# A change to a kernel

A Trainium2 kernel in Tile for eight cores. Each change is traced through the code before it is run; then its result is given, and at the end why.

## The inputs

From the reference program:

~~~python
kernel_name = 'mk_conv_seq_d2_conv_nhwc384_r2_1a9451'
~~~

The reference program's inputs, by name, type and shape, before any split over the cores:

~~~text
x: bfloat16 [8, 32, 32, 192]
L0_conv_w1: bfloat16 [32, 17, 8, 24, 24, 2]
L0_conv_b1: bfloat16 [32, 17, 8, 24, 2]
L0_conv_norm1_w: bfloat16 [192]
L0_conv_norm1_b: bfloat16 [192]
L0_conv_norm2_w: bfloat16 [192]
L0_conv_norm2_b: bfloat16 [192]
L0_conv_mlp_w1: bfloat16 [192, 768]
L0_conv_mlp_b1: bfloat16 [768]
L0_conv_mlp_w2: bfloat16 [768, 192]
L0_conv_mlp_b2: bfloat16 [192]
L1_conv_norm1_scale: bfloat16 [192]
L1_conv_norm1_bias: bfloat16 [192]
L1_conv_Wu: bfloat16 [192, 192]
L1_conv_bu: bfloat16 [192]
L1_conv_Wg: bfloat16 [192, 192]
L1_conv_bg: bfloat16 [192]
L1_conv_A: bfloat16 [192, 192]
L1_conv_norm2_scale: bfloat16 [192]
L1_conv_norm2_bias: bfloat16 [192]
L1_conv_mlp_w1: bfloat16 [192, 768]
L1_conv_mlp_b1: bfloat16 [768]
L1_conv_mlp_w2: bfloat16 [768, 192]
L1_conv_mlp_b2: bfloat16 [192]
~~~

## The kernel

This version passes the check below.

~~~python
import numpy as np
import ml_dtypes
from concourse import mybir, bass
from concourse.corewise_einops import SameChip
from concourse.libnrt import PhysicalAddress, get_dma_mask_from_physical, logical_to_physical_core_id
ACT = mybir.ActivationFunctionType
ALU = mybir.AluOpType
BF = mybir.dt.bfloat16
F32 = mybir.dt.float32
GROUPS = [list(range(8))]
def input_shard_spec():
    core = ("core_a", "core_b", "hbm")
    return {
        "x": (core, None, None, None),
        "L0_conv_w1": (core, None, None, None, None, None),
        "L0_conv_b1": (core, None, None, None, None),
    }
def _constants():
    sp = np.arange(1024)
    y, x = sp // 32, sp % 32
    hh, wf = np.meshgrid(np.arange(32), np.arange(17), indexing="ij")
    theta = 2 * np.pi * (hh[..., None] * y + wf[..., None] * x) / 32.0
    cos, sin = np.cos(theta), np.sin(theta)
    fwd = np.zeros((128, 4, 2, 8, 2, 2, 17))
    low = np.arange(512).reshape(128, 4)
    for par in range(2):
        for c, m in ((0, cos / 32), (1, -sin / 32)):
            for s in range(8):
                for hp in range(2):
                    h = 4 * s + 2 * hp + par
                    fwd[:, :, par, s, c, hp, :] = np.transpose(m[h][:, low], (1, 2, 0))
    fwd = fwd.reshape(128, 4, 2, 544)
    cw = np.zeros(640)
    cw[:544] = np.tile(np.where((np.arange(17) == 0) | (np.arange(17) == 16), 1.0, 2.0), 32)
    cw = np.ascontiguousarray(cw.reshape(5, 128).T).astype(np.float32)
    b = ml_dtypes.bfloat16
    return fwd.astype(b), cw, np.eye(128).astype(b)
def kernel(tc, ins, outs):
    nc = tc.nc
    out = outs[0]
    fwd_np, cw_np, id_np = _constants()
    fwd_d = nc.inline_tensor(fwd_np, "c_fwd")
    cw_d = nc.inline_tensor(cw_np, "c_cw")
    id_d = nc.inline_tensor(id_np, "c_id")
    w1d, b1d = ins["L0_conv_w1"], ins["L0_conv_b1"]
    import contextlib
    with contextlib.ExitStack() as st:
        cp = st.enter_context(tc.sbuf_pool(name="const", bufs=1))
        st_b = contextlib.ExitStack()
        bp_ = st_b.enter_context(tc.sbuf_pool(name="spec", bufs=1))
        ps = st_b.enter_context(tc.psum_pool(name="ps", bufs=6))
        def psum(name, shape=(128, 512), dtype=F32):
            return ps.tile(list(shape), dtype, name=name, tag="ps")
        def psum2(name, shape=(128, 512), dtype=F32):
            return ps.tile(list(shape), dtype, name=name, tag="ps2", bufs=2)
        rx = cp.tile([128, 2, 8, 3, 68], BF, name="rx")
        y1 = cp.tile([128, 2, 2, 8, 68], BF, name="y1")
        og = cp.tile([128, 8, 4, 384], BF, name="og")
        cc = st.enter_context(tc.collective(replica_groups=GROUPS, shared_outs=[rx[:], y1[:], og[:]], sems=10))
        sem = cc.sems
        def peers(arm):
            me = arm.logical % 8
            base = arm.logical - me
            for r in range(8):
                phys = logical_to_physical_core_id(base + r, arm.node_id_4)
                pa = PhysicalAddress.from_phys(phys, node_id=arm.node_id_4)
                yield r, pa, SameChip((phys ^ arm.pa.phys) & 7).queues
        def all_to_all(dst_of, src_of, s, acquire):
            for arm in tc.SwitchCoreId([mybir.EngineType.Pool], n=128):
                me = arm.logical % 8
                tr = [bass.RemoteDMATransfer(dma_engine_mask=q, src=src_of(r),
                                             dst=bass.Dst(dst_of(me), rid=pa.rid, pnc=pa.pnc, write_sem=s.sem))
                      for r, pa, q in peers(arm)]
                cc.remote_dma_fused(tr)
            cc.wait_inc(s, 16, acquire=acquire, expected_ns=2000)
        x_sb = cp.tile([128, 2, 4, 192], BF, name="x_sb")
        fwd = bp_.tile([128, 4, 2, 544], BF, name="fwd")
        cw = cp.tile([128, 5], F32, name="cw")
        rown = cp.tile([4, 128], BF, name="rown")
        ident = cp.tile([128, 128], BF, name="ident")
        zero = cp.tile([128, 512], BF, name="zero")
        eps5 = cp.tile([128, 1], F32, name="eps5")
        dummy = cp.tile([128, 1], F32, name="dummy")
        mhalf = cp.tile([128, 2], F32, name="mhalf")
        inv = cp.tile([128, 2, 5, 4, 128], BF, name="inv")
        rows = cp.tile([6, 192], BF, name="rows")
        brow = cp.tile([97, 1920], BF, name="brow")
        b2 = cp.tile([128, 2, 192], BF, name="b2")
        ma = cp.tile([128, 320], BF, name="ma")
        mb = cp.tile([128, 448], BF, name="mb")
        coln = cp.tile([128, 4], F32, name="coln")
        dcb = cp.tile([128, 2], F32, name="dcb")
        mv0 = cp.tile([128, 4, 2, 2], F32, name="mv0")
        s60 = cp.tile([128, 4, 2, 6], F32, name="s60")
        sd0 = cp.tile([128, 4, 2], F32, name="sd0")
        rs0 = cp.tile([128, 4, 2], F32, name="rs0")
        nm0 = cp.tile([128, 4, 2], F32, name="nm0")
        xs0 = bp_.tile([128, 2, 4, 192], BF, name="xs0")
        sd = bp_.tile([128, 2, 4, 8, 32], BF, name="sd")
        nbz = cp.tile([96, 3, 2, 97], BF, name="nbz")
        xTs = [cp.tile([97, 2, 256], BF, name=f"xT{q}") for q in range(4)]
        bdw = [bp_.tile([128, 68, 4, 32, 2], BF, name=f"bdw{h}") for h in range(2)]
        flat = [t[:].rearrange("p f j o c -> p (f j o c)").bitcast(F32) for t in bdw]
        NZ = 17 * 128
        def warm(n):
            for _ in range(n):
                wp = psum2("wp")
                nc.tensor.matmul(wp[:], lhsT=zero[:, 0:128], rhs=zero[:], start=True, stop=True)
        def clear(eng, h, lo, n):
            if eng is nc.scalar:
                eng.copy(flat[h][:, lo:lo + n], zero[:, 0:2].bitcast(F32).broadcast_to([128, n]))
            else:
                eng.memset(flat[h][:, lo:lo + n], 0.0)
        def load_w(h):
            for j in range(4):
                nc.sync.dma_start(out=bdw[h][32 * j:32 * j + 24, :, j, 0:24, :].rearrange("i f o c -> i f (o c)"),
                                  in_=w1d[:, :, 4 * h + j].rearrange("h w i o c -> i (h w) (o c)"))
                nc.sync.dma_start(out=bdw[h][32 * j + 24:32 * j + 25, :, j, 0:24, :].rearrange("i f o c -> i f (o c)"),
                                  in_=b1d[:, :, 4 * h + j].rearrange("h w o c -> (h w) (o c)").unsqueeze(0))
        def load96(name, n):
            w = cp.tile([96, 2, n], BF, name=f"r_{name}")
            nc.sync.dma_start(out=w[:], in_=ins[name].rearrange("(c p) n -> p c n", c=2))
            return w
        def load_w2(l):
            w2 = cp.tile([128, 6, 192], BF, name=f"w2{l}")
            nc.sync.dma_start(out=w2[:], in_=ins[f"L{l}_conv_mlp_w2"].rearrange("(p k) c -> p k c", p=128))
            return w2
        xin = ins["x"].rearrange("b (T yl) x c -> (b T) (yl x c)", T=2).rearrange("T (p r) -> p T r", p=128)
        ET = mybir.EngineType
        nc.gpsimd.memset(mhalf[:], -0.5)
        for q in range(2):
            clear(nc.gpsimd, 0, q * NZ, NZ)
        for q in range(3):
            clear(nc.gpsimd, 1, q * NZ, NZ)
        nc.gpsimd.memset(nbz[:], 0.0)
        for q in range(4):
            nc.gpsimd.memset(xTs[q][96:97, 0], 1.0)
        with tc.manual_schedule(engines={ET.DVE, ET.Activation, ET.SP}):
            nc.scalar.dma_start(out=x_sb[:, 1].rearrange("p t c -> p (t c)"), in_=xin[:, 1])
            nc.sync.dma_start(out=x_sb[:, 0].rearrange("p t c -> p (t c)"), in_=xin[:, 0])
            nc.scalar.dma_start(out=fwd[:, 2:4], in_=fwd_d[:, 2:4])
            nc.sync.dma_start(out=fwd[:, 0:2], in_=fwd_d[:, 0:2])
            nc.vector.memset(eps5[:], 1e-5)
            nc.vector.memset(zero[:], 0.0)
            nc.vector.memset(rown[:], 0.0)
            nc.vector.memset(rown[0:2].rearrange("r (j i) -> r j i", j=4)[:, :, 24:25], 1.0)
            for k, v in enumerate(("L0_conv_norm1_w", "L0_conv_norm1_b")):
                nc.sync.dma_start(out=rown[2 * k:2 * k + 2].rearrange("r (j i) -> r j i", j=4)[:, :, 0:24],
                                  in_=ins[v].rearrange("(h j i) -> h j i", h=2, j=4))
            nc.sync.dma_start(out=ident[:], in_=id_d[:])
            nc.sync.dma_start(out=cw[:], in_=cw_d[:])
            nc.scalar.activation(dummy[:], eps5[:], ACT.Sqrt)
            warm(18)
            nc.vector.memset(sd[:].rearrange("p a t b i -> p (a t b) i")[:, :, 24:32], 0.0)
            nc.vector.memset(sd[0:1, :, 0, :, 24:25], 32.0)
            clear(nc.vector, 0, 2 * NZ, NZ * 3 // 4)
            clear(nc.scalar, 0, 2 * NZ + NZ * 3 // 4, NZ // 4)
            for k in range(2):
                clear(nc.scalar, 0, 3 * NZ + k * NZ // 2, NZ // 2)
            load_w(0)
            def st0(tl):
                for T in range(2):
                    nc.vector.bn_stats(s60[:, tl, T], x_sb[:, T, tl])
                for T in range(2):
                    nc.vector.bn_aggr(mv0[:, tl, T], s60[:, tl, T])
            def rstd0(tls):
                nc.vector.reciprocal(rs0[:, tls], sd0[:, tls])
                nc.vector.scalar_tensor_tensor(out=nm0[:, tls], in0=mv0[:, tls, :, 0], scalar=-1.0, in1=rs0[:, tls],
                                               op0=ALU.mult, op1=ALU.mult)
            def apply0(tl):
                nc.scalar.activation(xs0[:, 1, tl], x_sb[:, 1, tl], ACT.Identity, scale=rs0[:, tl, 1:2], bias=nm0[:, tl, 1:2])
                nc.vector.tensor_scalar(out=xs0[:, 0, tl], in0=x_sb[:, 0, tl], scalar1=mv0[:, tl, 0, 0:1],
                                        scalar2=rs0[:, tl, 0:1], op0=ALU.subtract, op1=ALU.mult)
            def radix0(tl):
                for a, op in ((0, ALU.add), (1, ALU.subtract)):
                    nc.vector.tensor_tensor(out=sd[:, a, tl, :, 0:24],
                                            in0=xs0[:, 0, tl].rearrange("p (b i) -> p b i", b=8),
                                            in1=xs0[:, 1, tl].rearrange("p (b i) -> p b i", b=8), op=op)
            lo, hi = slice(0, 2), slice(2, 4)
            st0(0)
            st0(1)
            nc.scalar.activation(sd0[:, lo], mv0[:, lo, :, 1], ACT.Sqrt, bias=eps5[:])
            st0(2)
            rstd0(lo)
            apply0(0)
            apply0(1)
            radix0(0)
            st0(3)
            nc.scalar.activation(sd0[:, hi], mv0[:, hi, :, 1], ACT.Sqrt, bias=eps5[:])
            radix0(1)
            rstd0(hi)
            apply0(2)
            apply0(3)
            radix0(2)
            radix0(3)
            for k in range(4):
                clear(nc.scalar, 1, 3 * NZ + k * NZ // 4, NZ // 4)
            tpn = psum2("tpn", (128, 4), BF)
            nc.tensor.transpose(tpn[:], rown[:], ident[0:4, 0:4])
            nc.vector.tensor_copy(out=coln[:], in_=tpn[:])
            nc.vector.tensor_scalar(out=dcb[:], in0=coln[:, 2:4], scalar1=32.0, scalar2=None, op0=ALU.mult)
            for k, v in enumerate(("L0_conv_norm2_w", "L0_conv_norm2_b", "L1_conv_norm1_scale", "L1_conv_norm1_bias",
                                   "L1_conv_norm2_scale", "L1_conv_norm2_bias")):
                nc.sync.dma_start(out=rows[k:k + 1], in_=ins[v][:].unsqueeze(0))
            for l in range(2):
                nc.sync.dma_start(out=b2[:, l], in_=ins[f"L{l}_conv_mlp_b2"][:].unsqueeze(0).broadcast_to([128, 192]))
            load_w(1)
            o = 0
            boff = {}
            for v in ("L0_conv_mlp_b1", "L1_conv_bu", "L1_conv_bg", "L1_conv_mlp_b1"):
                n = ins[v].shape[0]
                nc.sync.dma_start(out=brow[96:97, o:o + n], in_=ins[v][:].unsqueeze(0))
                boff[v] = o
                o += n
            raw10 = load96("L0_conv_mlp_w1", 768)
            w20 = load_w2(0)
            rawg, rawu = load96("L1_conv_Wg", 192), load96("L1_conv_Wu", 192)
            A = ins["L1_conv_A"]
            nc.sync.dma_start(out=ma[:, 0:192], in_=A[0:128])
            nc.sync.dma_start(out=mb[0:64, 0:192], in_=A[128:192])
            nc.sync.dma_start(out=mb[64:128, 256:448], in_=A[128:192])
        tx = bp_.tile([128, 2, 8, 2, 4, 17], BF, name="tx")
        for h in range(2):
            for par in range(2):
                pf = [psum("pf") for _ in range(2)]
                for tl in range(4):
                    for c in range(2):
                        nc.tensor.matmul(pf[c][:, 0:272], lhsT=sd[:, par, tl, 4 * h:4 * h + 4, :].rearrange("p b i -> p (b i)"),
                                         rhs=fwd[:, tl, par].rearrange("p (s c f) -> p c s f", s=8, c=2)[:, c], start=(tl == 0), stop=(tl == 3))
                g = coln[:, h:h + 1]
                for c in range(2):
                    src = pf[c][:, 0:272].rearrange("p (s q w) -> p s q w", s=8, q=2)
                    dst = tx[:, h, :, c, par::2, :]
                    if c == 0:
                        nc.scalar.activation(dst, src, ACT.Copy, scale=g)
                    else:
                        nc.vector.tensor_scalar(out=dst, in0=src, scalar1=g, scalar2=None, op0=ALU.mult)
                    if c == 0 and par == 0:
                        nc.vector.tensor_scalar(out=tx[:, h, 0, 0, 0, 0:1], in0=pf[c][:, 0:1], scalar1=g,
                                                scalar2=dcb[:, h:h + 1], op0=ALU.mult, op1=ALU.add)
            all_to_all(lambda r: rx[:, h, r, 1:3].rearrange("p c f -> p (c f)"),
                       lambda r: tx[:, h, r].rearrange("p c q w -> p (c q w)"), sem[h], [rx[:, h]])
        ty = bp_.tile([128, 2, 2, 8, 2, 34], BF, name="ty")
        o1 = cp.tile([128, 2, 5, 2, 4, 24], BF, name="o1")
        cols = cp.tile([96, 2, 6], F32, name="cols")
        xb = cp.tile([128, 2, 4, 192], F32, name="xb")
        def neg(h):
            nc.vector.tensor_scalar(out=rx[:, h, :, 0, :], in0=rx[:, h, :, 2, :], scalar1=-1.0, scalar2=None, op0=ALU.mult)
        def mix(h, par):
            for hp in range(2):
                pm = psum("pm")
                pv = pm[:, 0:272].rearrange("p (w c b) -> p w c b", w=17, c=2)
                for w in range(17):
                    f = (2 * hp + par) * 17 + w
                    wt = bdw[h][:, f].rearrange("p j o c -> p (j o) c")
                    nc.tensor.matmul(pv[:, w], lhsT=wt[:, :, 0], rhs=rx[:, h, :, 1:3, f].rearrange("p b c -> p c b"),
                                     start=True, stop=False)
                    nc.tensor.matmul(pv[:, w], lhsT=wt[:, :, 1], rhs=rx[:, h, :, 0:2, f].rearrange("p b c -> p c b"),
                                     start=False, stop=True)
                src = pm[:, 0:272].rearrange("p (w c b) -> p b c w", w=17, c=2)
                dst = ty[:, h, par, :, :, 17 * hp:17 * hp + 17]
                if hp == 0:
                    nc.scalar.activation(dst, src, ACT.Relu)
                else:
                    nc.vector.tensor_scalar(out=dst, in0=src, scalar1=0.0, scalar2=None, op0=ALU.max)
            all_to_all(lambda r: y1[:, h, par, r], lambda r: ty[:, h, par, r].rearrange("p c f -> p (c f)"),
                       sem[2 + 2 * h + par], [y1[:, h, par]])
        def turn(h, par):
            tp = psum("tpo", (128, 5, 128), BF)
            for kt in range(5):
                n = 128 if kt < 4 else 32
                nc.tensor.transpose(tp[0:n, kt], y1[:, h, par].rearrange("p r f -> p (r f)")[:, 128 * kt:128 * kt + n], ident[:])
            for n, ks in ((128, slice(0, 4)), (32, slice(4, 5))):
                src = tp[0:n, ks].rearrange("p k (j o) -> p k j o", j=4)[:, :, :, 0:24]
                dst = o1[0:n, par, ks, h]
                if par == 0:
                    nc.vector.tensor_copy(out=dst, in_=src)
                else:
                    nc.scalar.copy(dst, src)
        class Fold:
            def __init__(self, raw, n, l, bias, spread=False):
                self.a = raw, n, l, bias, spread
                self.f = cp.tile([97, 2, 320 if spread else n], BF, name=f"f_{bias}")
            def scale(self):
                raw, n, l, bias, spread = self.a
                f = self.f
                src = [raw[:, c] if spread else raw[:, c].rearrange("i (p k) -> i k p", k=6) for c in range(2)]
                dst = [f[0:96, c, 0:n] if spread else f[0:96, c].rearrange("i (k p) -> i k p", k=6) for c in range(2)]
                nc.scalar.activation(dst[0], src[0], ACT.Copy, scale=cols[:, 0, 2 * l:2 * l + 1])
                nc.vector.tensor_scalar(out=dst[1], in0=src[1], scalar1=cols[:, 1, 2 * l:2 * l + 1], scalar2=None, op0=ALU.mult)
            def shift(self, psum):
                raw, n, l, bias, spread = self.a
                f = self.f
                step = min(n, 384)
                for o in range(0, n, step):
                    pb = psum("pb")
                    for c in range(2):
                        nc.tensor.matmul(pb[0:97, 0:step], lhsT=nbz[:, l, c], rhs=raw[:, c, o:o + step], start=(c == 0), stop=(c == 1))
                    dst, src = f[96:97, 0, o:o + step], pb[96:97, 0:step]
                    add = brow[96:97, boff[bias] + o:boff[bias] + o + step]
                    if not spread:
                        dst = f[96:97, 0].rearrange("i (k p) -> i k p", k=6)[:, :, o // 6:(o + step) // 6]
                        src, add = (v.rearrange("i (p k) -> i k p", k=6) for v in (src, add))
                    nc.vector.tensor_tensor(out=dst, in0=src, in1=add, op=ALU.add)
                if spread:
                    nc.gpsimd.memset(f[:, :, 192:256], 0.0)
                    nc.vector.tensor_copy(out=f[:, 0, 256:320], in_=f[:, 0, 128:192])
                    nc.vector.tensor_copy(out=f[0:96, 1, 256:320], in_=f[0:96, 1, 128:192])
        raw11 = cp.tile([96, 2, 768], BF, name="raw11")
        w21 = cp.tile([128, 6, 192], BF, name="w21")
        fold10 = Fold(raw10, 768, 0, "L0_conv_mlp_b1")
        foldg = Fold(rawg, 192, 1, "L1_conv_bg", True)
        foldu = Fold(rawu, 192, 1, "L1_conv_bu", True)
        fold11 = Fold(raw11, 768, 2, "L1_conv_mlp_b1")
        f10, fg, fu, f11 = fold10.f, foldg.f, foldu.f, fold11.f
        with tc.manual_schedule(engines={ET.PE, ET.DVE, ET.Activation}):
            for c in range(2):
                tpc = psum2("tpc", (96, 6), BF)
                nc.tensor.transpose(tpc[:], rows[:, 96 * c:96 * c + 96], ident[0:6, 0:6])
                nc.vector.tensor_copy(out=cols[:, c], in_=tpc[:])
                nc.vector.tensor_copy(out=nbz[:, :, c, 96], in_=tpc[:, 1::2])
            for par in range(2):
                for kt in range(5):
                    n = 128 if kt < 4 else 32
                    tp = psum("tpi", (128, 4, 128), BF)
                    for tl in range(4):
                        nc.tensor.transpose(tp[0:n, tl], fwd[:, tl, par, 128 * kt:128 * kt + n], ident[:])
                    if kt % 2 == 0:
                        nc.scalar.activation(inv[0:n, par, kt], tp[0:n], ACT.Copy, scale=cw[0:n, kt:kt + 1])
                    else:
                        nc.vector.tensor_scalar(out=inv[0:n, par, kt], in0=tp[0:n], scalar1=cw[0:n, kt:kt + 1], scalar2=None, op0=ALU.mult)
            neg(0)
            mix(0, 0)
            for T in range(2):
                nc.vector.tensor_tensor(out=xb[:, T], in0=x_sb[:, T], in1=b2[:, 0:1].broadcast_to([128, 4, 192]), op=ALU.add)
            mix(0, 1)
            neg(1)
            mix(1, 0)
            turn(0, 0)
            fold10.scale()
            mix(1, 1)
            nc.vector.memset(raw11[0:1, 0, 0:2], 0.0)
            nc.vector.memset(w21[0:1, 0, 0:2], 0.0)
            turn(0, 1)
            fold10.shift(psum2)
            turn(1, 0)
            warm(2)
            turn(1, 1)
        nc.sync.dma_start(out=raw11[:], in_=ins["L1_conv_mlp_w1"].rearrange("(c p) n -> p c n", c=2))
        nc.sync.dma_start(out=w21[:], in_=ins["L1_conv_mlp_w2"].rearrange("(p k) c -> p k c", p=128))
        st_b.close()
        wk = st.enter_context(tc.sbuf_pool(name="work", bufs=1))
        pq = st.enter_context(tc.psum_pool(name="pq", bufs=2))
        def work(name, q, shape, dtype=BF, bufs=1):
            return wk.tile(shape, dtype, name=name, tag=f"{name}{q}", bufs=bufs)
        nc.vector.memset(ma[:, 192:256], 0.0)
        nc.vector.memset(mb[0:64, 192:448], 0.0)
        nc.vector.memset(mb[64:128, 0:192], 0.0)
        nc.vector.tensor_copy(out=ma[:, 256:320], in_=ma[:, 128:192])
        nc.vector.tensor_copy(out=mb[64:128, 192:256], in_=mb[64:128, 384:448])
        def psq(name, q, shape=(128, 512), dtype=F32):
            return pq.tile(list(shape), dtype, name=name, tag=f"ps{q}")
        def norm_T(q, src, eps):
            mv = work("mv", q, [128, 2, 2], F32)
            for t in range(2):
                s6 = work("s6", q, [128, 6], F32, bufs=2)
                nc.vector.bn_stats(s6[:], src[:, t])
                nc.vector.bn_aggr(mv[:, t], s6[:])
            ve = work("ve", q, [128, 2], F32)
            nc.vector.tensor_scalar(out=ve[:], in0=mv[:, :, 1], scalar1=eps, scalar2=None, op0=ALU.add)
            rs = work("rs", q, [128, 2], F32)
            nc.gpsimd.tensor_tensor(out=rs[:], in0=ve[:], in1=mhalf[:], op=ALU.pow)
            xh = work("xh", q, [128, 2, 192], BF)
            nm = work("nm", q, [128, 1], F32)
            nc.vector.scalar_tensor_tensor(out=nm[:], in0=mv[:, 1, 0:1], scalar=-1.0, in1=rs[:, 1:2], op0=ALU.mult, op1=ALU.mult)
            nc.scalar.activation(xh[:, 1], src[:, 1], ACT.Identity, scale=rs[:, 1:2], bias=nm[:])
            nc.vector.tensor_scalar(out=xh[:, 0], in0=src[:, 0], scalar1=mv[:, 0, 0:1], scalar2=rs[:, 0:1],
                                    op0=ALU.subtract, op1=ALU.mult)
            tp = psq("tpx", q, (96, 2, 256), BF)
            for t in range(2):
                for c in range(2):
                    nc.tensor.transpose(tp[:, c, 128 * t:128 * t + 128], xh[:, t, 96 * c:96 * c + 96], ident[:])
            nc.scalar.copy(xTs[q][0:96], tp[:])
            return xTs[q]
        def mlp(q, xT, f, w2, func):
            hid = work("hid", q, [128, 6, 256], BF, bufs=2)
            for kk in range(3):
                ph = psq("ph", q)
                for k in (2 * kk, 2 * kk + 1):
                    ks = slice(128 * k, 128 * k + 128)
                    d = ph[:, 256 * (k % 2):256 * (k % 2) + 256]
                    nc.tensor.matmul(d, lhsT=f[0:97, 0, ks], rhs=xT[0:97, 0], start=True, stop=False)
                    nc.tensor.matmul(d, lhsT=f[0:96, 1, ks], rhs=xT[0:96, 1], start=False, stop=True)
                nc.scalar.activation(hid[:, 2 * kk:2 * kk + 2].rearrange("p k n -> p (k n)"), ph[:], func)
            po = psq("po", q)
            for t in range(2):
                for k in range(6):
                    nc.tensor.matmul(po[:, 192 * t:192 * t + 192], lhsT=hid[:, k, 128 * t:128 * t + 128], rhs=w2[:, k],
                                     start=(k == 0), stop=(k == 5))
            return po[:, 0:384].rearrange("p (t c) -> p t c", t=2)
        def proj(q, f, xT):
            dst = psq("pj", q)
            for c, n in ((0, 97), (1, 96)):
                nc.tensor.matmul(dst[:, 0:256], lhsT=f[0:n, c, 0:128], rhs=xT[0:n, c], start=(c == 0), stop=(c == 1))
            for i, (t, c, n) in enumerate(((0, 0, 97), (0, 1, 96), (1, 0, 97), (1, 1, 96))):
                nc.tensor.matmul(dst[:, 256:384], lhsT=f[0:n, c, 128 + 64 * t:256 + 64 * t], rhs=xT[0:n, c, 128 * t:128 * t + 128],
                                 start=(i == 0), stop=(i == 3))
            return dst[:, 0:384]
        def mat_a(q, src):
            dst = psq("pa", q)
            nc.tensor.matmul(dst[:, 0:256], lhsT=ma[:, 0:128], rhs=src[:, 0:256], start=True, stop=False)
            nc.tensor.matmul(dst[:, 0:128], lhsT=mb[:, 0:128], rhs=src[:, 256:384], start=False, stop=False)
            nc.tensor.matmul(dst[:, 128:256], lhsT=mb[:, 256:384], rhs=src[:, 256:384], start=False, stop=True)
            nc.tensor.matmul(dst[:, 256:384], lhsT=mb[:, 128:256], rhs=src[:, 256:384], start=True, stop=False)
            nc.tensor.matmul(dst[:, 256:384], lhsT=ma[:, 128:256], rhs=src[:, 0:128], start=False, stop=False)
            nc.tensor.matmul(dst[:, 256:384], lhsT=ma[:, 192:320], rhs=src[:, 128:256], start=False, stop=True)
            return dst[:, 0:384]
        xs = [work("xs", q, [128, 2, 192], F32) for q in range(4)]
        x1 = [work("x1", q, [128, 2, 192], F32) for q in range(4)]
        hs, x2, xr2, xT2 = [None] * 4, [None] * 4, [None] * 4, [None] * 4
        for pair in range(2):
            for t in range(2):
                q = 2 * pair + t
                pe = psq("pe", q)
                for par in range(2):
                    for kt in range(5):
                        n = 128 if kt < 4 else 32
                        nc.tensor.matmul(pe[:, 192 * par:192 * par + 192], lhsT=inv[0:n, par, kt, 2 * pair + t],
                                         rhs=o1[0:n, par, kt].rearrange("p h j o -> p (h j o)"), start=(kt == 0), stop=(kt == 4))
                ev = work("ev", q, [128, 192], F32)
                nc.scalar.copy(ev[:], pe[:, 0:192])
                for T, op in ((0, ALU.add), (1, ALU.subtract)):
                    nc.vector.tensor_tensor(out=xs[2 * pair + T][:, t], in0=ev[:], in1=pe[:, 192:384], op=op)
        def chain(q):
            pair, T = q // 2, q % 2
            xT = norm_T(q, xs[q], 1e-5)
            xr = work("xr", q, [128, 2, 192], F32)
            nc.gpsimd.tensor_tensor(out=xr[:], in0=xs[q][:], in1=xb[:, T, 2 * pair:2 * pair + 2], op=ALU.add)
            yield
            po = mlp(q, xT, f10, w20, ACT.Gelu)
            nc.vector.tensor_tensor(out=x1[q][:], in0=po, in1=xr[:], op=ALU.add)
            yield
            xT = norm_T(q, x1[q], 1e-6)
            yield
            pg = proj(q, fg, xT)
            pu = proj(q, fu, xT)
            th = work("th", q, [128, 384])
            nc.scalar.activation(th[:], pg, ACT.Tanh, scale=0.5)
            u = work("u", q, [128, 384])
            nc.scalar.copy(u[:], pu)
            gt = work("gt", q, [128, 384])
            nc.vector.tensor_scalar(out=gt[:], in0=th[:], scalar1=0.5, scalar2=0.5, op0=ALU.mult, op1=ALU.add)
            gu = work("gu", q, [128, 384])
            nc.vector.tensor_tensor(out=gu[:], in0=gt[:], in1=u[:], op=ALU.mult)
            v = work("v", q, [128, 384])
            nc.vector.tensor_tensor(out=v[:], in0=u[:], in1=gu[:], op=ALU.subtract)
            h = v
            yield
            for step in range(7):
                pa = mat_a(q, h)
                he = work("he", q, [128, 384])
                nc.scalar.copy(he[:], pa)
                hm = work("hm", q, [128, 384])
                nc.vector.tensor_tensor(out=hm[:], in0=he[:], in1=gt[:], op=ALU.mult)
                h = work("h", q, [128, 384], BF, bufs=2)
                eng = nc.gpsimd if (q + step) % 3 == 0 else nc.vector
                eng.tensor_tensor(out=h[:], in0=hm[:], in1=v[:], op=ALU.add)
                yield
            tp = psq("tph", q, (128, 2, 192), BF)
            for t in range(2):
                nc.tensor.transpose(tp[:, t, 0:128], h[:, 128 * t:128 * t + 128], ident[:])
            nc.tensor.transpose(tp[:, :, 128:192], h[:, 256:384], ident[:])
            x2 = work("x2", q, [128, 2, 192], F32)
            nc.vector.tensor_tensor(out=x2[:], in0=tp[:], in1=x1[q][:], op=ALU.add)
            xT = norm_T(q, x2, 1e-6)
            xr2 = work("xr2", q, [128, 2, 192], F32)
            nc.gpsimd.tensor_tensor(out=xr2[:], in0=x2[:], in1=b2[:, 1:2].broadcast_to([128, 2, 192]), op=ALU.add)
            yield
            po = mlp(q, xT, f11, w21, ACT.Gelu_apprx_tanh)
            ot = work("ot", q, [128, 2, 192])
            nc.vector.tensor_tensor(out=ot[:], in0=po, in1=xr2[:], op=ALU.add)
            send(q, ot)
            yield
        ov = out.rearrange("b y x c -> b (y x) c").rearrange("b (T p q t) c -> b p q T (t c)", T=2, p=128, q=2)
        def send(q, ot):
            s = sem[6 + q]
            otf = ot[:].rearrange("p t c -> p (t c)")
            for arm in tc.SwitchCoreId([mybir.EngineType.Pool, mybir.EngineType.SP], n=128):
                me = arm.logical % 8
                if me != 0:
                    _, pa, _ = next(peers(arm))
                    mask = get_dma_mask_from_physical(arm.pa.phys, pa.phys)
                    cc.remote_dma_fused([bass.RemoteDMATransfer(
                        dma_engine_mask=mask, src=otf, dst=bass.Dst(og[:, me, q], rid=pa.rid, pnc=pa.pnc, write_sem=s.sem))])
                else:
                    tot = 0
                    for r, pa, _ in peers(arm):
                        if r:
                            tot += bin(get_dma_mask_from_physical(pa.phys, arm.pa.phys)).count("1")
                    nc.sync.dma_start(out=ov[0, :, q // 2, q % 2], in_=otf)
                    cc.wait_inc(s, tot, acquire=[og[:, :, q]])
                    for r in range(1, 8):
                        nc.sync.dma_start(out=ov[r, :, q // 2, q % 2], in_=og[:, r, q])
        chains = [chain(q) for q in range(4)]
        for stage in range(13):
            if stage in (2, 6):
                for k, f in enumerate((foldg, foldu) if stage == 2 else (fold11,)):
                    f.scale()
                    f.shift(lambda n: psq(n, k))
            for c in chains:
                next(c)
~~~

## The check

Each version is built for the chip and then run in the instruction-level simulator with its race detector on. The run must end, and the outputs must be finite and agree with the reference within bounds. A version can fail by a data race, a semaphore race, a deadlock, NaN or inf, wrong values, a read of memory that it has not written, or a refusal by the build. The simulator fills memory that was never written with NaN and refuses most reads of bytes that still belong to an earlier tile. Tile gives a tile its slot at its first write; tiles of one tag take their slots in the order in which the code first writes them, while other ready work may be reordered; a deadlock over slots is found when the kernel is built. The race detector takes semaphore waits and drains, with what follows from them, as order. Queue order serves between TensorE's matmuls and transposes, except in the row-tile case below; on another engine it does not order a compute instruction's write after an earlier compute instruction's read, whatever the distance. It also counts as data races, when nothing orders them, two engines on one PSUM bank and 32-partition quadrant, reads included; two matmuls from different row tiles of one tiling mode into one bank and quadrant; and two Pool instructions in which different Q7 cores both read or both write the same 16 partitions, the cores being counted from each operand's start partition. A wait on an engine's compute instruction covers its earlier compute instructions. Most reads of SBUF or PSUM bytes last written under another tensor's name are refused, padding included.

## Change 1, to the kernel above

~~~diff
--- before.py
+++ after.py
@@ -48,11 +48,11 @@
         cp = st.enter_context(tc.sbuf_pool(name="const", bufs=1))
         st_b = contextlib.ExitStack()
         bp_ = st_b.enter_context(tc.sbuf_pool(name="spec", bufs=1))
-        ps = st_b.enter_context(tc.psum_pool(name="ps", bufs=6))
+        ps = st_b.enter_context(tc.psum_pool(name="ps", bufs=7))
         def psum(name, shape=(128, 512), dtype=F32):
             return ps.tile(list(shape), dtype, name=name, tag="ps")
         def psum2(name, shape=(128, 512), dtype=F32):
-            return ps.tile(list(shape), dtype, name=name, tag="ps2", bufs=2)
+            return ps.tile(list(shape), dtype, name=name, tag="ps2", bufs=1)
         rx = cp.tile([128, 2, 8, 3, 68], BF, name="rx")
         y1 = cp.tile([128, 2, 2, 8, 68], BF, name="y1")
         og = cp.tile([128, 8, 4, 384], BF, name="og")
@@ -96,6 +96,7 @@
         rs0 = cp.tile([128, 4, 2], F32, name="rs0")
         nm0 = cp.tile([128, 4, 2], F32, name="nm0")
         xs0 = bp_.tile([128, 2, 4, 192], BF, name="xs0")
+        tx = bp_.tile([128, 2, 8, 2, 4, 17], BF, name="tx")
         sd = bp_.tile([128, 2, 4, 8, 32], BF, name="sd")
         nbz = cp.tile([96, 3, 2, 97], BF, name="nbz")
         xTs = [cp.tile([97, 2, 256], BF, name=f"xT{q}") for q in range(4)]
@@ -132,10 +133,11 @@
             clear(nc.gpsimd, 0, q * NZ, NZ)
         for q in range(3):
             clear(nc.gpsimd, 1, q * NZ, NZ)
+        clear(nc.gpsimd, 1, 3 * NZ, NZ // 2)
         nc.gpsimd.memset(nbz[:], 0.0)
         for q in range(4):
             nc.gpsimd.memset(xTs[q][96:97, 0], 1.0)
-        with tc.manual_schedule(engines={ET.DVE, ET.Activation, ET.SP}):
+        with tc.manual_schedule(engines={ET.DVE, ET.Activation, ET.SP, ET.PE}):
             nc.scalar.dma_start(out=x_sb[:, 1].rearrange("p t c -> p (t c)"), in_=xin[:, 1])
             nc.sync.dma_start(out=x_sb[:, 0].rearrange("p t c -> p (t c)"), in_=xin[:, 0])
             nc.scalar.dma_start(out=fwd[:, 2:4], in_=fwd_d[:, 2:4])
@@ -193,18 +195,38 @@
             apply0(3)
             radix0(2)
             radix0(3)
-            for k in range(4):
-                clear(nc.scalar, 1, 3 * NZ + k * NZ // 4, NZ // 4)
             tpn = psum2("tpn", (128, 4), BF)
             nc.tensor.transpose(tpn[:], rown[:], ident[0:4, 0:4])
             nc.vector.tensor_copy(out=coln[:], in_=tpn[:])
             nc.vector.tensor_scalar(out=dcb[:], in0=coln[:, 2:4], scalar1=32.0, scalar2=None, op0=ALU.mult)
+            for k in range(2):
+                clear(nc.scalar, 1, 3 * NZ + NZ // 2 + k * NZ // 4, NZ // 4)
+            pf = {}
+            for tl in range(4):
+                for h in range(2):
+                    for par in range(2):
+                        for c in range(2):
+                            if tl == 0:
+                                pf[h, par, c] = psum("pf")
+                            nc.tensor.matmul(pf[h, par, c][:, 0:272], lhsT=sd[:, par, tl, 4 * h:4 * h + 4, :].rearrange("p b i -> p (b i)"),
+                                             rhs=fwd[:, tl, par].rearrange("p (s c f) -> p c s f", s=8, c=2)[:, c], start=(tl == 0), stop=(tl == 3))
+            for h in range(2):
+                g = coln[:, h:h + 1]
+                for par in range(2):
+                    for c in range(2):
+                        src = pf[h, par, c][:, 0:272].rearrange("p (s q w) -> p s q w", s=8, q=2)
+                        dst = tx[:, h, :, c, par::2, :]
+                        if c == 0:
+                            nc.scalar.activation(dst, src, ACT.Copy, scale=g)
+                        else:
+                            nc.vector.tensor_scalar(out=dst, in0=src, scalar1=g, scalar2=None, op0=ALU.mult)
+                nc.scalar.activation(tx[:, h, 0, 0, 0, 0:1], pf[h, 0, 0][:, 0:1], ACT.Identity, scale=g, bias=dcb[:, h:h + 1])
+            load_w(1)
             for k, v in enumerate(("L0_conv_norm2_w", "L0_conv_norm2_b", "L1_conv_norm1_scale", "L1_conv_norm1_bias",
                                    "L1_conv_norm2_scale", "L1_conv_norm2_bias")):
                 nc.sync.dma_start(out=rows[k:k + 1], in_=ins[v][:].unsqueeze(0))
             for l in range(2):
                 nc.sync.dma_start(out=b2[:, l], in_=ins[f"L{l}_conv_mlp_b2"][:].unsqueeze(0).broadcast_to([128, 192]))
-            load_w(1)
             o = 0
             boff = {}
             for v in ("L0_conv_mlp_b1", "L1_conv_bu", "L1_conv_bg", "L1_conv_mlp_b1"):
@@ -219,25 +241,7 @@
             nc.sync.dma_start(out=ma[:, 0:192], in_=A[0:128])
             nc.sync.dma_start(out=mb[0:64, 0:192], in_=A[128:192])
             nc.sync.dma_start(out=mb[64:128, 256:448], in_=A[128:192])
-        tx = bp_.tile([128, 2, 8, 2, 4, 17], BF, name="tx")
         for h in range(2):
-            for par in range(2):
-                pf = [psum("pf") for _ in range(2)]
-                for tl in range(4):
-                    for c in range(2):
-                        nc.tensor.matmul(pf[c][:, 0:272], lhsT=sd[:, par, tl, 4 * h:4 * h + 4, :].rearrange("p b i -> p (b i)"),
-                                         rhs=fwd[:, tl, par].rearrange("p (s c f) -> p c s f", s=8, c=2)[:, c], start=(tl == 0), stop=(tl == 3))
-                g = coln[:, h:h + 1]
-                for c in range(2):
-                    src = pf[c][:, 0:272].rearrange("p (s q w) -> p s q w", s=8, q=2)
-                    dst = tx[:, h, :, c, par::2, :]
-                    if c == 0:
-                        nc.scalar.activation(dst, src, ACT.Copy, scale=g)
-                    else:
-                        nc.vector.tensor_scalar(out=dst, in0=src, scalar1=g, scalar2=None, op0=ALU.mult)
-                    if c == 0 and par == 0:
-                        nc.vector.tensor_scalar(out=tx[:, h, 0, 0, 0, 0:1], in0=pf[c][:, 0:1], scalar1=g,
-                                                scalar2=dcb[:, h:h + 1], op0=ALU.mult, op1=ALU.add)
             all_to_all(lambda r: rx[:, h, r, 1:3].rearrange("p c f -> p (c f)"),
                        lambda r: tx[:, h, r].rearrange("p c q w -> p (c q w)"), sem[h], [rx[:, h]])
         ty = bp_.tile([128, 2, 2, 8, 2, 34], BF, name="ty")
@@ -314,11 +318,6 @@
         fold11 = Fold(raw11, 768, 2, "L1_conv_mlp_b1")
         f10, fg, fu, f11 = fold10.f, foldg.f, foldu.f, fold11.f
         with tc.manual_schedule(engines={ET.PE, ET.DVE, ET.Activation}):
-            for c in range(2):
-                tpc = psum2("tpc", (96, 6), BF)
-                nc.tensor.transpose(tpc[:], rows[:, 96 * c:96 * c + 96], ident[0:6, 0:6])
-                nc.vector.tensor_copy(out=cols[:, c], in_=tpc[:])
-                nc.vector.tensor_copy(out=nbz[:, :, c, 96], in_=tpc[:, 1::2])
             for par in range(2):
                 for kt in range(5):
                     n = 128 if kt < 4 else 32
@@ -331,20 +330,27 @@
                         nc.vector.tensor_scalar(out=inv[0:n, par, kt], in0=tp[0:n], scalar1=cw[0:n, kt:kt + 1], scalar2=None, op0=ALU.mult)
             neg(0)
             mix(0, 0)
-            for T in range(2):
-                nc.vector.tensor_tensor(out=xb[:, T], in0=x_sb[:, T], in1=b2[:, 0:1].broadcast_to([128, 4, 192]), op=ALU.add)
             mix(0, 1)
             neg(1)
             mix(1, 0)
+            for c in range(2):
+                tpc = psum2("tpc", (96, 6), BF)
+                nc.tensor.transpose(tpc[:], rows[:, 96 * c:96 * c + 96], ident[0:6, 0:6])
+                nc.vector.tensor_copy(out=cols[:, c], in_=tpc[:])
+                nc.vector.tensor_copy(out=nbz[:, :, c, 96], in_=tpc[:, 1::2])
             turn(0, 0)
+            for T in range(2):
+                nc.vector.tensor_tensor(out=xb[:, T], in0=x_sb[:, T], in1=b2[:, 0:1].broadcast_to([128, 4, 192]), op=ALU.add)
             fold10.scale()
             mix(1, 1)
             nc.vector.memset(raw11[0:1, 0, 0:2], 0.0)
             nc.vector.memset(w21[0:1, 0, 0:2], 0.0)
             turn(0, 1)
+            warm(1)
             fold10.shift(psum2)
+            warm(1)
             turn(1, 0)
-            warm(2)
+            warm(1)
             turn(1, 1)
         nc.sync.dma_start(out=raw11[:], in_=ins["L1_conv_mlp_w1"].rearrange("(c p) n -> p c n", c=2))
         nc.sync.dma_start(out=w21[:], in_=ins["L1_conv_mlp_w2"].rearrange("(p k) c -> p k c", p=128))
~~~

### Trace

1. The diff, hunk by hunk.
   - Pool `ps`: default `bufs` 6 to 7; tag `ps2` goes from 2 to 1.
   - `tx` is allocated earlier in `spec`, same shape.
   - Pool clears half of the last quarter of `flat[1]`.
   - The first `manual_schedule` now includes `ET.PE`.
   - The Activation clears of `flat[1]` shrink to two and come after `tpn`.
   - The forward transform moves into the block: a dict `pf` of PSUM tiles with `tl` outermost, then evacuation into `tx`. The DC fix moves from Vector to Activation.
   - `load_w(1)` moves before the `rows` and `b2` loads.
   - The old transform is removed; `all_to_all` stays.
   - The `tpc` transposes and the `xb` adds move later, and `warm` calls are spread around `fold10.shift`.

2. PSUM space. Each tile of `psum` is `(128, 512)` in F32: 512 × 4 = 2048 bytes, one bank. The Trainium skill's PSUM page gives 8 banks per partition. Tag `ps` takes 7 and `ps2` takes 1, so the sum is 8. The pool fits exactly, as 6 + 2 did. `st_b.close()` still precedes `pq`, so the second phase is unaffected.

3. `clear` ranges of `flat[1]`. `NZ` = 17 × 128 = 2176 words. A partition of `bdw` has 68 × 4 × 32 × 2 = 17408 bf16, which is 8704 words = 4 `NZ`. Pool covers 0 to 6528, then 6528 to 7616. Activation covers 7616 to 8160 and 8160 to 8704. Every word is covered once, with no overlap. `load_w(1)` follows the clears in the code, so the tracked write-after-write dependence orders the DMAs after them.

4. `tx` early. Its bytes per partition are 2 × 8 × 2 × 4 × 17 × 2 = 4352, as before, so the pool total does not change. The c = 0 and c = 1 writes with `par::2` for both `par` cover all of it before the sends read it.

5. The DC fix. `nc.scalar.activation(tx[:, h, 0, 0, 0, 0:1], pf[h, 0, 0][:, 0:1], ACT.Identity, scale=g, bias=dcb[:, h:h + 1])` computes `g * x + dcb`, the same formula as the removed Vector line. Scale and bias as `[128,1]` operands are allowed by the Trainium skill's ScalarE page, and PSUM input is readable there. It overwrites an element that the earlier Activation copy wrote; the dependence is tracked. It also keeps `pf[h, 0, 0]` live until this line.

6. Tag `ps2` with one slot. `warm(18)` writes 18 tiles nobody reads, each released after its own matmul, so they rotate through one slot. `tpn` follows, is read by `tensor_copy` into `coln`, and is released. In the second block each `tpc` is read by two Vector copies before the next `tpc` transpose needs the slot, and those copies stand before it in code order. The two `pb` tiles of `fold10.shift` are each consumed by a `tensor_tensor` inside their own loop trip. None of these needs two slots at once.

7. Tag `ps` in the moved transform: how many `pf` tiles are live together? At `tl == 0` the loops run `h` in 2, `par` in 2, `c` in 2, and each trip executes `pf[h, par, c] = psum("pf")`. That is 2 × 2 × 2 = 8 tiles, all with tag `ps`. By hand:
   - (0,0,0) takes slot 0, (0,0,1) slot 1, (0,1,0) slot 2, (0,1,1) slot 3.
   - (1,0,0) takes slot 4, (1,0,1) slot 5, (1,1,0) slot 6.
   - (1,1,1) is the eighth, and `bufs=7` leaves no free slot.

8. Can an earlier tile be released before the eighth's first matmul? Slot 0 comes free only after every accessor of `pf[0,0,0]`: the matmuls at `tl` = 1, 2, 3, the Activation copy into `tx`, and the DC line. In the code the `tl = 1` matmul of `pf[0,0,0]` comes after the `tl = 0` matmul of `pf[1,1,1]`. The same holds for the other six: each has three more matmuls at later `tl`. At that point zero of the seven tiles have had their last matmul.

9. Could PE run the `tl = 1` to `3` matmuls of the first tile ahead? They need no new slot. However, the block is now `manual_schedule(engines={ET.DVE, ET.Activation, ET.SP, ET.PE})`, so the PE stream keeps the order written. The matmul of `pf[1,1,1]` heads the PE queue and waits for a slot, while the matmuls that would lead to a release stand behind it. The cycle closes: eighth matmul waits for the release of an older `pf`, the release waits for that tile's evacuation, the evacuation waits for its `tl = 3` matmul, and that matmul stands behind the eighth. The free `ps2` bank cannot help, since it belongs to another tag.

10. In the old code `pf = [psum("pf") for _ in range(2)]` with `tl` inside held only two tiles per `(h, par)`, with evacuation before the next pair was needed for reuse. With six slots that never exhausted the tag; the new nest removes this property.

11. Remaining places. `rows` is loaded before the `tpc` transposes by DMA and read under its own name. `cols` is written by the `tpc` copies before `fold10.scale()` reads it. `nbz` column 96 is written before `fold10.shift`, after the Pool memset of `nbz`. `xb` is written before `chain` reads it, with `b2` loaded earlier. `turn` and `mix` keep their `ps` tiles short-lived. No fault is found in these moves.

12. Weighing. One fault stands: eight concurrently accumulating tiles on a tag of seven slots, with the PE order fixed. It depends on no timing and occurs on every schedule. It is neither a space refusal, since 7 + 1 banks fit, nor a race. The forecast is a deadlock over slots, found when the kernel is built, at the first matmul into `pf[1, 1, 1]`.

Verdict before the run: it deadlocks (chance of passing: 3 in 100).

### Result

The version deadlocked.

~~~text
concourse.bass_interp.DeadlockException: Deadlock detected!
Tile pf_276 (needed by I-277, InstMatmult from kernel.py::211) is waiting for a slot of tag 'ps' of pool 'ps' (bufs=7); all of that tag's slots are held by pf_262, pf_264, pf_266, pf_268, pf_270, pf_272, pf_274.
If the tiles on a line above must be live at the same time, raise bufs= for their tag or give some of them another tag.
Core 0, ins I-278, InstMatmult from kernel.py::211 deadlocked waiting for instruction I-277, InstMatmult from kernel.py::211 to start in instruction I-278
Core 0, ins I-279, InstMatmult from kernel.py::211 deadlocked waiting for instruction I-278, InstMatmult from kernel.py::211 to start in instruction I-279
Core 0, ins I-286, InstMatmult from kernel.py::211 deadlocked waiting for instruction I-285, InstMatmult from kernels/tile_own_e
~~~

## Trying a fix

Step 7 found this fault: pf_276 is the eighth tile, pf[1, 1, 1], and the seven named from pf_262 to pf_274 hold all of tag ps (bufs=7). The repair here supplies an eighth slot; the ps2 bank is idle once tpn is copied.

~~~diff
--- before.py
+++ after.py
@@ -208,5 +208,5 @@
                         for c in range(2):
                             if tl == 0:
-                                pf[h, par, c] = psum("pf")
+                                pf[h, par, c] = (psum2 if (h, par, c) == (1, 1, 1) else psum)("pf")
                             nc.tensor.matmul(pf[h, par, c][:, 0:272], lhsT=sd[:, par, tl, 4 * h:4 * h + 4, :].rearrange("p b i -> p (b i)"),
                                              rhs=fwd[:, tl, par].rearrange("p (s c f) -> p c s f", s=8, c=2)[:, c], start=(tl == 0), stop=(tl == 3))
~~~

Seven pf tiles take tag ps and the eighth takes ps2, so all eight accumulate at once within 7 + 1 = 8 banks. The eighth waits only for the copy of tpn into coln, which stands earlier in the Vector order and needs no pf tile, so no cycle forms. The next ps2 tile, tpc, comes after the evacuation. The remaining risk is a second fault that the deadlock hid in the moved loads, transposes or folds; none is seen. Chance of passing: 87 in 100.

The patched version passed the check.

The run confirms the repair in simulation (not on a chip): seven `pf` tiles on `ps` and one on `ps2` cure the fault, with `tl` still outermost. "waits only for the copy" is true of the slot; the matmul also needs `sd` and `fwd`. Given up is the `ps2` slot until `pf[1, 1, 1]` is evacuated. Putting `tl` inside `h` would need four tiles at once, untested. No moved hunk was tested alone.

## Why change 1 failed

The rule comes from Tile's slots: a tile takes a slot of its own tag at its first write and gives it back after its last access, so a free bank under another tag does not count. Before the change `tl` stood inside, with two `pf` tiles per `(h, par)` on six slots. The evacuation of each pair was written before the next pair's matmuls, so a pair that had to wait found its release ahead of it. After the change the first matmuls of all eight tiles are written before any tile's second matmul, so the eighth waits on seven slots whose releases all stand behind it.

On a chip. The build stops while the instructions are being ordered, so no program exists and nothing reaches a chip.

The trace in hindsight. The forecast was right. Steps 7 to 9 decided it and hold. Two other steps are worded falsely. Step 2 says that each tile of `psum` is `(128, 512)` in F32, while `tpo` and `tpi` are smaller BF tiles; a PSUM slot for tiles of at most 2048 bytes per partition, as here, is padded to one bank, so the count of 8 stands. Step 10 says that the old nest "never exhausted the tag", but its four pairs are eight tiles on six slots, so the fourth pair may have to wait; it cannot deadlock, because the evacuation of an earlier pair is written before it.

Step 9 rests partly on a guess, that on PE `manual_schedule` "keeps the order written"; the printed lines do not define it, and the message now shows that order. What the build would do with `ET.PE` left out of the set is not run. The result bears out step 12, which expected a deadlock over slots and no space refusal. The failing version never ran, so it left steps 3 to 6 and 11 unsettled. The patched version keeps all those lines, the single `ps2` slot of step 6 included, and passes, so no second fault was hidden there that the check finds.

To carry over. When a reduction loop is moved outside the loops that create accumulators, count the tiles of that tag that are live at once in the order written, each from its first write to its last access (the evacuation included), and compare that with the tag's own `bufs`, not with the pool's total of banks. Where the engine keeps that order, a count above `bufs` deadlocks if every tile that holds a slot still has a matmul or other access on that engine behind the first write that waits.
